# A change to a kernel

A Trainium2 kernel in raw Bass. Each change is traced through the code before it is run; then its result is given, and at the end why.

## The inputs

The reference program's inputs, by name, type and shape:

~~~text
x: float32 [256, 512]
src: int32 [4352]
dst: int32 [4352]
edge_weight: float32 [4352]
L0_gnn_W: float32 [512, 512]
L0_gnn_b: float32 [512]
L0_mix_W_qkv: float32 [512, 1536]
L0_mix_random_matrix: float32 [64, 32]
L0_mix_W_out: float32 [512, 512]
L0_mix_b_out: float32 [512]
L0_ffn_Wg: float32 [512, 8]
L0_ffn_bg: float32 [8]
L0_ffn_W1: float32 [8, 512, 64]
L0_ffn_b1: float32 [8, 64]
L0_ffn_W2: float32 [8, 64, 512]
L0_ffn_b2: float32 [8, 512]
L1_gnn_weight: float32 [512, 512]
L1_gnn_bias: float32 [512]
L1_mix_w_qkv: float32 [1536, 512]
L1_mix_b_qkv: float32 [1536]
L1_mix_w_proj: float32 [512, 512]
L1_mix_b_proj: float32 [512]
L1_mix_w_feat: float32 [256, 512]
L1_ffn_ln1_g: float32 [512]
L1_ffn_ln1_b: float32 [512]
L1_ffn_Wr: float32 [512, 64]
L1_ffn_codebook: float32 [64, 64]
L1_ffn_W1: float32 [64, 512, 64]
L1_ffn_b1: float32 [64, 64]
L1_ffn_W2: float32 [64, 64, 512]
L1_ffn_b2: float32 [64, 512]
L1_ffn_Ws1: float32 [512, 1024]
L1_ffn_bs1: float32 [1024]
L1_ffn_Ws2: float32 [1024, 512]
L1_ffn_bs2: float32 [512]
L1_ffn_ffln_g: float32 [512]
L1_ffn_ffln_b: float32 [512]
L1_ffn_Wf1: float32 [512, 64]
L1_ffn_bf1: float32 [64]
L1_ffn_Wf2: float32 [64, 512]
L1_ffn_bf2: float32 [512]
~~~

## The kernel

This version passes the check below. Parts that the changes do not touch are left out, as marked.

~~~python
from contextlib import ExitStack
import numpy as np
import concourse.bass as bass
from concourse import mybir
ALU = mybir.AluOpType
ACT = mybir.ActivationFunctionType
F32 = mybir.dt.float32
F32R = mybir.dt.float32r
F16 = mybir.dt.float16
I32 = mybir.dt.int32
U32 = mybir.dt.uint32
P = 128
T = 256
D = 512
NT = T // P
KT = D // P
EDGES = 4352
ET = EDGES // P
HEADS = 8
HD = D // HEADS
FD = HD // 2
E0 = 8
E1 = 64
DFF = 64
M1 = 256
SHARED_GROUPS = 2
GROUPS = SHARED_GROUPS + E1 * DFF // D
LN_EPS = 1e-5
NORM_EPS = 1e-6
DENOM_EPS = 1e-8
# ... lines 31 to 36 stand in the diff
SLOTS = 4
RAWS = 3
UNSPLIT = 2
V0, GNN0, OUT0, UP0, DOWN0, GNN1, K1, Q1, V1, PROJ1, FFN1 = range(11)
STATIC_AT = K1
def ffn1_blocks():
    order = [("up", 0)]
    for g in range(GROUPS):
        if g + 1 < GROUPS:
            order.append(("up", g + 1))
        order.append(("down", g))
    return order
FFN1_ORDER = ffn1_blocks()
BLOCKS = FFN1 + len(FFN1_ORDER)
# ... lines 51 to 57 left out
SM_R, SM_WG = 0, HD
SMALL = HD + KT * E0
ST_FEAT, ST_RF = 0, KT * M1
ROW_GNN0, ROW_OUT0 = 3, 4
ROW_GNN1, ROW_PROJ1, ROW_V1, ROW_SH, ROW_F2 = 0, 1, 2, 3, 4
NORMS = (("ln0", 2), ("z", 2), ("ln1", 2), ("ln2", 2), ("ln4", 2), ("ln3", 2), ("ln5", 2))
LN = (("ln0", 2), ("ln1", 2), ("ln2", 2), ("ln3", 2), ("ln5", 2))
CUTS = (("ln0", 2), ("fold", 4), ("q", 1), ("k", 1), ("v", 2), ("adj", 2), ("pr", 2), ("kv", 1), ("z", 2), ("ln1", 2),
        ("ln2", 2), ("sup", 2), ("k1", 2), ("q1", 2), ("kp", 1), ("v1", 2), ("qp", 1), ("kv1", 2), ("y1", 2),
        ("ln4", 2), ("ln5", 2))
SERIES = {
    "bn": LN, "mv": LN, "var": LN, "rstd": LN, "xn": NORMS,
    "turned": tuple(n for n in NORMS if n[0] != "ln3"), "hi": CUTS, "lo": CUTS, "affine": (("ln4", 4), ("ln5", 4)), "affine2": (("ln4", 4), ("ln5", 4)),
# ... lines 71 to 77 stand in the diff
    before = 0
    for other, times in SERIES.get(what, ()):
        if other == stage:
            return f"all_{what}", before
        before += times
    return name, 0
def nth(name, n):
    return series(name)[1] + n
def last_use(i):
    if i < FFN1:
        return (("v_done", 2), ("g_done", 2), ("o_done", 2), ("ffn0_up", 2),
                ("ffn0_out", 2), ("s_done", 2), ("k1_done", 2), ("q1_done", 2), ("v1_done", 2), ("p1_done", 2))[i]
    kind, g = FFN1_ORDER[i - FFN1]
    return f"ffn1_{kind}", 2 * g + 2
def gnn_kernel(nc, x, src, dst, ew, stream, cols, small, bg, rows0, rows1, codebook, b2_0, b2_1, wf2, out):
    with ExitStack() as ctx:
        def sb(name, shape, dt=F32):
            return ctx.enter_context(nc.sbuf_tensor(name, shape, dt))
        sems = {}
        def sem(name):
            name = series(name)[0]
            if name not in sems:
                sems[name] = ctx.enter_context(nc.semaphore(name))
            return sems[name]
        bank = [ctx.enter_context(nc.psum_tensor(f"bank{i}", [P, 512], F32)) for i in range(8)]
        raw = sb("raw", [P, RAWS, 2048])
        w_hi = [sb(f"w_hi{i}", [P, 2048], F32R) for i in range(SLOTS)]
        w_lo = [sb(f"w_lo{i}", [P, 2048], F32R) for i in range(SLOTS)]
        st_hi = sb("static_hi", [P, 2048], F32R)
        st_lo = sb("static_lo", [P, 2048], F32R)
        xs = sb("xs", [P, NT, D])
        base = sb("base", [P, NT, D])
# ... lines 110 to 117 stand in the diff
        wide_lo = sb("wide_lo", [P, 2048], F32R)
        qf_hi = sb("qf_hi", [P, 512], F32R)
        qf_lo = sb("qf_lo", [P, 512], F32R)
        kf_hi = sb("kf_hi", [P, 512], F32R)
        kf_lo = sb("kf_lo", [P, 512], F32R)
        fa = sb("fa", [P, 1024])
        fb = sb("fb", [P, 1024])
        adj_hi = sb("adj_hi", [P, 2, 512], F32R)
        adj_lo = sb("adj_lo", [P, 2, 512], F32R)
        sel = sb("sel", [P, E1 * DFF], F16)
        rows = sb("rows", [P, 5, D])
        colsb = sb("colsb", [P, COLS])
        smr = sb("small_raw", [P, SMALL])
        b2s = sb("b2s", [P, D])
        cbs = sb("cbs", [64, E1])
        bgs = sb("bgs", [P, E0])
        ident = sb("ident", [P, P])
        iota = sb("iota", [P, T])
        blockmask = sb("blockmask", [P, 256])
        edge_i = sb("edge_i", [P, 2, ET], I32)
        edge_f = sb("edge_f", [P, 2, ET])
# ... lines 139 to 145 stand in the diff
        warm = sb("warm", [P, 2])
        st = sb("bnst", [P, NT, 6])
        mv = sb("mv", [P, NT, 2])
        ve = sb("ve", [P, NT])
# ... lines 150 to 156 stand in the diff
        nrm = sb("nrm", [P, 2, 8])
        rden = sb("rden", [P, 2, 8])
        lg = sb("logits", [P, NT, E1])
        pe_ = sb("expl", [P, NT, E0])
        top = sb("top", [P, NT, 8])
        topi = sb("topi", [P, NT, 8], U32)
        topf = sb("topf", [P, NT, 8])
        wk = sb("wk", [P, NT, 8])
        comb = sb("comb", [P, NT, P])
        comb2 = xn[:, 1, 0:NT * P].rearrange("p (n e) -> p n e", n=NT)
        combT = blockmask
        combT16 = iota[:, 0:T // 2].bitcast(F16)
        rT = xn[0:64, 0, 0:T]
        iota2 = smr[:, 0:64].bitcast(F16)
        deg = sb("deg", [P, NT])
        degr = sb("degr", [P, NT])
        block = ctx.enter_context(nc.Block())
        hots = (adj_hi[:, :, :].rearrange("p a b -> p (a b)"), adj_lo[:, :, :].rearrange("p a b -> p (a b)"),
                pr_hi[:, :], pr_lo[:, :])
        def flat(t):
            return t[:, :, :].rearrange("p a b -> p (a b)")
        def f32(ap):
            return ap.bitcast(F32)
        def tile_of(t, tt):
# ... lines 181 to 186 stand in the diff
        def _(sp):
            sp.dma_start(edge_i[:, 0, :], src).then_inc(sem("src_in"), 16)
            for tt in range(NT):
                sp.dma_start(xs[:, tt, :], x[tt * P:(tt + 1) * P, :]).then_inc(sem(f"x{tt}_in"), 16)
            def load(r):
                if r >= RAWS + UNSPLIT:
                    sp.wait_ge(sem("raw_used"), r - RAWS - UNSPLIT + 1)
                elif r >= RAWS:
                    sp.wait_ge(sem("fold_done"), nth("fold_done", 2 * (r - RAWS) + 2))
                sp.dma_start(raw[:, r % RAWS, :], stream[r]).then_inc(sem(f"raw_in{r % RAWS}"), 16)
            sp.dma_start(smr[:, :], small).then_inc(sem("small_in"), 16)
            load(0)
            sp.dma_start(bgs[:, :], bg[0, :].partition_broadcast(P)).then_inc(sem("bg_in"), 16)
# ... lines 200 to 218 left out
        def _(pool):
# ... lines 220 to 233 left out
            pool.iota(blockmask[:, :], [[1, 4], [0, HD]], 0, 0,
# ... lines 235 to 238 left out
            for tt in range(NT):
                pool.wait_ge(sem(f"x{tt}_in"), 16)
                pool.tensor_tensor(base[:, tt, :], xs[:, tt, :], rows[:, ROW_OUT0, :],
                                   ALU.add).then_inc(sem("base0"), 1)
            for tt in range(NT):
                pool.wait_ge(sem("base0"), tt + 1)
                pool.tensor_tensor(base[:, tt, :], base[:, tt, :], rows[:, ROW_GNN0, :],
                                   ALU.add).then_inc(sem("base0"), 1)
            def base1():
                pool.wait_ge(sem("rows1_in"), 16)
                for n, row in enumerate((ROW_GNN1, ROW_PROJ1)):
                    for tt in range(NT):
# ... lines 251 to 254 left out
                        pool.tensor_tensor(base[:, tt, :], (base if n else xs)[:, tt, :], rows[:, row, :],
                                           ALU.add).then_inc(sem("base1"), 1)
            def base2():
                pool.wait_ge(sem("rows2_in"), 16)
                for tt in range(NT):
                    pool.wait_ge(sem("ln3_xn"), nth("ln3_xn", tt + 1))
                    pool.tensor_tensor(base[:, tt, :], xs[:, tt, :], fa[:, tt * D:(tt + 1) * D],
                                       ALU.add).then_inc(sem("base2"), 1)
                for tt in range(NT):
                    pool.wait_ge(sem("base2"), tt + 1)
                    pool.tensor_tensor(base[:, tt, :], base[:, tt, :], rows[:, ROW_F2, :],
                                       ALU.add).then_inc(sem("base2"), 1)
            def low(i):
                pool.wait_ge(sem("hi_cut"), i + 1)
                pool.tensor_tensor(w_lo[i % SLOTS][:, :], raw[:, raw_index(i) % RAWS, :],
                                   f32(w_hi[i % SLOTS][:, :]), ALU.subtract).then_inc(sem("raw_used"), 1)
            def low_static():
                pool.wait_ge(sem("static_hi_cut"), 1)
                pool.tensor_tensor(st_lo[:, :], raw[:, RAW_STATIC % RAWS, :], f32(st_hi[:, :]),
                                   ALU.subtract).then_inc(sem("raw_used"), 1)
            for i in range(BLOCKS):
# ... lines 276 to 293 left out
                low(i)
            rsqrt("ln5")
            for tt in range(NT):
                pool.wait_ge(sem("hmoe"), tt + 1)
                pool.wait_ge(sem("base2"), 4)
                pool.tensor_tensor(base[:, tt, :], base[:, tt, :], fa[:, tt * D:(tt + 1) * D],
                                   ALU.add).then_inc(sem("base3"), 1)
# ... lines 301 to 303 left out
        def _(pe):
            def mm3(o, a_hi, a_lo, b_hi, b_lo, first, last):
                pe.matmul(o, a_hi, b_hi, start=first, stop=False)
                pe.matmul(o, a_hi, b_lo, start=False, stop=False)
                return pe.matmul(o, a_lo, b_hi, start=False, stop=last)
# ... lines 309 to 329 left out
            def tokens_out(tag, banks, i, tt, kts=range(KT)):
                weights_ready(pe, i)
                for kt in kts:
                    a = slice(kt * T + tt * P, kt * T + (tt + 1) * P)
                    b = slice(kt * D, (kt + 1) * D)
                    ins = mm3(bank[banks[tt]][:, :], xT_hi[:, a], xT_lo[:, a], w_hi[i % SLOTS][:, b],
# ... lines 336 to 351 left out
            def fold(n, m):
                pe.wait_ge(sem("small_in"), 16)
                pe.wait_ge(sem(f"raw_in{n}"), 16)
                for kt in range(KT):
                    a = slice(kt * D + m * P, kt * D + (m + 1) * P)
                    o = bank[2 + 2 * n + m // 2][:, (m % 2) * T + kt * HD:(m % 2) * T + (kt + 1) * HD]
                    ins = pe.matmul(o, raw[:, n, a], smr[:, SM_R:SM_R + HD], start=True, stop=True)
                if m % 2 == 1:
                    ins.then_inc(sem("fold_done"), 1)
            def query(m):
                pe.wait_ge(sem("ln0_lo"), nth("ln0_lo", 2))
                pe.wait_ge(sem("fold_lo"), nth("fold_lo", 2))
                for kt in range(KT):
                    a = slice(kt * 512 + m * P, kt * 512 + (m + 1) * P)
                    b = slice(kt * T, (kt + 1) * T)
                    ins = mm3(bank[2][:, m * T:(m + 1) * T], wide_hi[:, a], wide_lo[:, a], xT_hi[:, b], xT_lo[:, b],
# ... lines 368 to 370 left out
            def key(tt):
                pe.wait_ge(sem("fold_lo"), nth("fold_lo", 4))
                for kt in range(KT):
                    a = slice(kt * T + tt * P, kt * T + (tt + 1) * P)
                    b = slice(kt * 512 + T, kt * 512 + 2 * T)
                    ins = mm3(bank[3][:, tt * T:(tt + 1) * T], xT_hi[:, a], xT_lo[:, a], wide_hi[:, b],
# ... lines 377 to 388 left out
            for j in range(ET):
                edges(j)
                if j in (TURN_AT, TURN_AT + 1):
                    turn("ln0", j - TURN_AT)
                if FOLD_AT <= j < FOLD_AT + 2 * KT:
                    fold((j - FOLD_AT) // KT, (j - FOLD_AT) % KT)
                if j in (QUERY_AT, QUERY_AT + 1):
                    query(j - QUERY_AT)
                if j in (KEY_AT, KEY_AT + 1):
                    key(j - KEY_AT)
                if VALUE_AT <= j < VALUE_AT + NT * KT:
                    tokens_out("v_done", (4, 5), V0, (j - VALUE_AT) // KT, ((j - VALUE_AT) % KT,))
                if GNN_AT <= j < GNN_AT + NT * KT:
                    tokens_out("g_done", (6, 7), GNN0, (j - GNN_AT) // KT, ((j - GNN_AT) % KT,))
            pe.wait_ge(sem("k_lo"), nth("k_lo", 1))
# ... lines 404 to 418 stand in the diff
                    a = slice(part * T + tt * P, part * T + (tt + 1) * P)
                    b = slice(h * D, (h + 1) * D)
                    ins = mm3(bank[tt][:, :], adj_hi[:, h, a], adj_lo[:, h, a], pr_hi[:, b], pr_lo[:, b],
                              h == 0, h == 1)
                ins.then_inc(sem(tag), 1)
            keep_clock(6, 4, w_hi[OUT0 % SLOTS][:, :])
            pe.wait_ge(sem("pr_lo"), nth("pr_lo", 2))
# ... lines 426 to 433 stand in the diff
                for m in range(2):
                    a = slice(m * T + tt * P, m * T + (tt + 1) * P)
                    ins = mm3(bank[3][:, 64 + 8 * tt + 4 * m:68 + 8 * tt + 4 * m], qf_hi[:, a], qf_lo[:, a],
                              ks_hi[:, m, :], ks_lo[:, m, :], True, True)
            ins.then_inc(sem("norms_done"), 1)
            for tt in range(NT):
                for m in range(2):
                    a = slice(m * T + tt * P, m * T + (tt + 1) * P)
                    b = slice(m * 256, (m + 1) * 256)
                    ins = mm3(bank[4 + tt][:, b], qf_hi[:, a], qf_lo[:, a], xT_hi[:, b], xT_lo[:, b], True, True)
                ins.then_inc(sem("z_done"), 1)
            weights_ready(pe, OUT0)
            for tt in range(NT):
                turn("z", tt)
            for tt in range(NT):
                tokens_after("o_done", bank[2 + tt][:, :], OUT0, tt, v_hi, v_lo, "z")
# ... lines 450 to 457 left out
            def up_part(tag, i, g, j, mm):
                for kt in range(KT):
                    a = slice(kt * D + (2 * j + mm) * P, kt * D + (2 * j + mm + 1) * P)
                    b = slice(kt * T, (kt + 1) * T)
                    ins = mm3(bank[2 + j][:, mm * T:(mm + 1) * T], w_hi[i % SLOTS][:, a],
# ... lines 463 to 476 left out
            def down_part(i, g, tt, m, first):
                a = slice((g % 2) * 1024 + m * T + tt * P, (g % 2) * 1024 + m * T + (tt + 1) * P)
                b = slice(m * D, (m + 1) * D)
                return mm3(bank[tt][:, :], wide_hi[:, a], wide_lo[:, a], w_hi[i % SLOTS][:, b],
# ... lines 481 to 502 left out
            for tt in range(NT):
                turn("ln1", tt)
                keep_clock(4, 0, adj_hi[:, 0, :])
                pe.wait_ge(sem("ln1_full"), tt + 1)
                for kt in range(KT):
                    a = slice(kt * T + tt * P, kt * T + (tt + 1) * P)
                    b = slice(SM_WG + kt * E0, SM_WG + (kt + 1) * E0)
                    ins = pe.matmul(bank[4][:, 8 + tt * 8:16 + tt * 8], fb[:, a], smr[:, b], start=(kt == 0),
# ... lines 511 to 530 left out
            def turned_out(tag, banks, i):
                weights_ready(pe, i)
                for m in range(KT):
                    for kt in range(KT):
                        a = slice(kt * D + m * P, kt * D + (m + 1) * P)
                        b = slice(kt * T, (kt + 1) * T)
                        ins = mm3(bank[banks[m // 2]][:, (m % 2) * T:(m % 2 + 1) * T], w_hi[i % SLOTS][:, a],
# ... lines 538 to 542 left out
            def features(n, name, b):
                pe.wait_ge(sem(f"{name}_lo"), nth(f"{name}_lo", 2))
                for tt in range(NT):
                    for kt in range(KT):
                        a = slice(n * 1024 + kt * T + tt * P, n * 1024 + kt * T + (tt + 1) * P)
                        f = slice(ST_FEAT + kt * M1, ST_FEAT + (kt + 1) * M1)
                        ins = mm3(bank[b][:, tt * M1:(tt + 1) * M1], wide_hi[:, a], wide_lo[:, a], st_hi[:, f],
                                  st_lo[:, f], kt == 0, kt == KT - 1)
                ins.then_inc(sem(f"{name}_feat"), 1)
            def norms(name, sq, c):
                pe.wait_ge(sem(f"{name}_sum"), 2)
                for tt in range(NT):
                    ins = pe.matmul(bank[7][:, c + tt:c + tt + 1], sq[:, tt * P:(tt + 1) * P], ones32[:, 0:1],
# ... lines 556 to 567 left out
            for tt in range(NT):
                pe.wait_ge(sem("qp"), tt + 1)
                for m in range(2):
                    ins = pe.transpose(bank[3][:, m * T + tt * P:m * T + (tt + 1) * P],
                                       fb[:, tt * M1 + m * P:tt * M1 + (m + 1) * P], ident[:, :])
            ins.then_inc(sem("qp_turned"), 1)
            pe.wait_ge(sem("q1_nb"), 1)
            pe.wait_ge(sem("kp_lo"), nth("kp_lo", 1))
            pe.wait_ge(sem("v1_lo"), nth("v1_lo", 2))
            for m in range(2):
                for tt in range(NT):
                    a = slice(tt * M1 + m * P, tt * M1 + (m + 1) * P)
                    b = slice(tt * D, (tt + 1) * D)
# ... lines 581 to 591 stand in the diff
            pe.wait_ge(sem("kv1_lo"), nth("kv1_lo", 2))
            for kt in range(KT):
                for m in range(2):
                    a = slice(m * D + kt * P, m * D + (kt + 1) * P)
                    b = slice(m * T, (m + 1) * T)
                    ins = mm3(bank[4 + kt // 2][:, (kt % 2) * T:(kt % 2 + 1) * T], xT_hi[:, a], xT_lo[:, a],
# ... lines 598 to 610 stand in the diff
                parts = [(v_hi[:, kt * T + tt * P:kt * T + (tt + 1) * P], v_lo[:, kt * T + tt * P:kt * T + (tt + 1) * P],
                          w_hi[PROJ1 % SLOTS][:, kt * D:(kt + 1) * D], w_lo[PROJ1 % SLOTS][:, kt * D:(kt + 1) * D])
                         for kt in range(KT)]
                grouped(bank[2 + tt][:, :], parts, "a", "y1_lo", 2).then_inc(sem("p1_done"), 1)
            def router_and_f(tag, b, t0, t1, split, n):
                pe.wait_ge(sem(f"{split}_hi"), nth(f"{split}_hi", n))
                parts = [(st_hi[:, ST_RF + kt * P:ST_RF + (kt + 1) * P], st_lo[:, ST_RF + kt * P:ST_RF + (kt + 1) * P],
                          xT_hi[:, kt * T + t0:kt * T + t1], xT_lo[:, kt * T + t0:kt * T + t1]) for kt in range(KT)]
                grouped(bank[b][:, t0:t1], parts, "b", f"{split}_lo", n).then_inc(sem(tag), 1)
            for tt in range(NT):
                turn("ln4", tt, True)
                keep_clock((10, 8)[tt], 0, st_hi[:, :])
            router_and_f("r_done", 4, 0, T, "ln4", 2)
# ... lines 624 to 656 left out
            for tt in range(NT):
                pe.wait_ge(sem("f1_silu"), tt + 1)
                pe.matmul(bank[6 + tt][:, :], fb[64:P, tt * P:(tt + 1) * P], b2s[64:P, :], start=True,
                          stop=True).then_inc(sem("f2_done"), 1)
        @block.scalar
        def _(act):
# ... lines 663 to 677 left out
            def high(tag, o, i, wait, n, scale=1.0):
                act.wait_ge(sem(wait), nth(wait, n))
                act.activation(o, i, ACT.Copy, scale=scale).then_inc(sem(f"{tag}_hi"), 1)
            def high_turned(tag, o, tt):
                high(tag, tile_of(o, tt), tile_of_bank(6 + tt), f"{tag}_turned", tt + 1)
            def affine_high(tag, g, b, tt):
                act.wait_ge(sem(f"{tag}_turned"), nth(f"{tag}_turned", tt + 1))
                for kt in range(KT // 2, KT):
                    act.activation(fb[:, kt * T + tt * P:kt * T + (tt + 1) * P],
# ... lines 687 to 689 left out
                high(tag, tile_of(xT_hi, tt), tile_of(fb, tt), f"{tag}_affine", 2 * tt + 2)
            def high_fold(n, h):
                high("fold", folded(wide_hi, n, h), bank[2 + 2 * n + h][:, :].rearrange("p (m c) -> p m c", m=2),
# ... lines 693 to 697 left out
            for j in range(ET):
# ... lines 699 to 702 left out
                if j in (4, 5):
                    high_turned("ln0", xT_hi, j - 4)
                if j in (8, 10, 12, 14):
                    high_fold((j - 8) // 4, (j - 8) // 2 % 2)
                if j in (9, 15, 21, 26):
                    high_block((9, 15, 21, 26).index(j))
                if j == 17:
                    elu_exp("q", fa[:, 0:512], fa[:, 512:1024])
                if j == 19:
                    high("q", qf_hi[:, :], fb[:, 0:512], "q_f", 1)
                if j == 20:
                    elu_exp("k", fb[:, 512:1024], xn[:, 0, :])
                if j == 22:
# ... lines 716 to 722 stand in the diff
                high("adj", adj_hi[:, h, :], bank[h][:, :], "hot_used", ET)
            for tt in range(NT):
                high("pr", pr_hi[:, tt * D:(tt + 1) * D], bank[6 + tt][:, :], "g_done", tt + 1)
            high("kv", xT_hi[:, 0:512], fb[:, 0:512], "kv_f", 2)
            high_block(5)
            high_static()
            for tt in range(NT):
                high_turned("z", v_hi, tt)
            for tt in range(NT):
                act.wait_ge(sem("ln1_turned"), nth("ln1_turned", tt + 1))
                act.activation(tile_of(fb, tt), tile_of_bank(6 + tt), ACT.Copy).then_inc(sem("ln1_full"), 1)
                high_turned("ln1", xT_hi, tt)
            for tt in range(NT):
# ... lines 736 to 755 left out
            for tt in range(NT):
                high("sup", pr_hi[:, tt * D:(tt + 1) * D], bank[tt][:, :], "s_done", tt + 1)
            for name, n, f, sq in (("k1", 0, fa, flat(xn)), ("q1", 1, fb, fa)):
                for h in range(2):
                    a = slice(h * 512, (h + 1) * 512)
                    high(name, wide_hi[:, n * 1024 + h * 512:n * 1024 + (h + 1) * 512], f[:, a], f"{name}_f",
# ... lines 762 to 770 left out
            for tt in range(NT):
                act.wait_ge(sem("k1_feat"), 1)
                act.activation(fb[:, 512 + tt * M1:512 + (tt + 1) * M1], bank[6][:, tt * M1:(tt + 1) * M1], ACT.Exp,
                               bias=nrm[:, 0, tt:tt + 1]).then_inc(sem("kp"), 1)
            high("kp", kf_hi[:, :], fb[:, 512:1024], "kp", 2, M1 ** -0.5)
# ... lines 776 to 778 left out
            for tt in range(NT):
                act.activation(fb[:, tt * M1:(tt + 1) * M1], bank[2][:, tt * M1:(tt + 1) * M1], ACT.Exp,
                               bias=nrm[:, 1, tt:tt + 1]).then_inc(sem("qp"), 1)
            for tt in range(NT):
                high("v1", v_hi[:, tt * D:(tt + 1) * D], xn[:, tt, :], "v1_f", tt + 1)
            high_block(12)
            high("qp", qf_hi[:, :], bank[3][:, :], "qp_turned", 1, M1 ** -0.5)
            for m in range(2):
                high("kv1", xT_hi[:, m * D:(m + 1) * D], bank[(6, 2)[m]][:, :], "kv1_done", m + 1)
            for h in range(2):
                high("y1", v_hi[:, h * 512:(h + 1) * 512], bank[4 + h][:, :], "y1_turned", h + 1)
# ... lines 790 to 807 left out
            for tt in range(NT):
                a = slice(tt * P, (tt + 1) * P)
                act.wait_ge(sem("f1_done"), tt + 1)
                act.activation(fb[64:P, a], bank[2 + tt][64:P, a], ACT.Silu,
                               bias=colsb[64:P, COL_BF1:COL_BF1 + 1]).then_inc(sem("f1_silu"), 1)
        @block.vector
        def _(dve):
            def stats(tag, tile, tt, event, n):
# ... lines 816 to 820 left out
                if tag == "ln3":
                    dve.tensor_scalar(ve2[:, tt:tt + 1], mv[:, tt, 1:2], 1.0 + LN_EPS, LN_EPS * LN_EPS, ALU.mult,
                                      ALU.add).then_inc(sem("normed_var"), 1)
                dve.tensor_scalar(ve[:, tt:tt + 1], mv[:, tt, 1:2], LN_EPS, None, ALU.add)\
                   .then_inc(sem(f"{tag}_var"), 1)
            def normalize(tag, tile, tt, out):
                dve.wait_ge(sem(f"{tag}_rstd"), nth(f"{tag}_rstd", tt + 1))
                dve.tensor_scalar(out, tile, mv[:, tt, 0:1], rstd[:, tt:tt + 1], ALU.subtract,
                                  ALU.mult).then_inc(sem(f"{tag}_xn"), 1)
            def low(tag, o, i, hi, n=1):
                dve.wait_ge(sem(f"{tag}_hi"), nth(f"{tag}_hi", n))
                dve.tensor_tensor(o, i, f32(hi), ALU.subtract).then_inc(sem(f"{tag}_lo"), 1)
            def low_turned(tag, lo, hi, tt):
                low(tag, tile_of(lo, tt), tile_of_bank(6 + tt), tile_of(hi, tt), tt + 1)
            x_tiles = [xs[:, tt, :] for tt in range(NT)]
            xn_tiles = [xn[:, tt, :] for tt in range(NT)]
# ... lines 837 to 843 stand in the diff
            dve.memset(pcol[64:P, 3:4], 1.0 / LO_SCALE).then_inc(sem("pcol_made"), 1)
            dve.wait_ge(sem("src_in"), 16)
            dve.wait_ge(sem("dst_in"), 16)
            dve.tensor_copy(edge_f[:, :, :], edge_i[:, :, :]).then_inc(sem("edges"), 1)
            dve.wait_ge(sem("ew_in"), 16)
            dve.tensor_copy(ew_hi[:, :], ewf[:, :]).then_inc(sem("ew_cut"), 1)
            dve.wait_ge(sem("ew_cut"), 1)
            dve.tensor_tensor(ew_lo[:, :], ewf[:, :], f32(ew_hi[:, :]), ALU.subtract).then_inc(sem("ew_cut"), 1)
            dve.wait_ge(sem("edges"), 1)
            dve.wait_ge(sem("ew_cut"), 2)
            dve.wait_ge(sem("iota_made"), 1)
            def low_fold(n, h):
                low("fold", folded(wide_lo, n, h), bank[2 + 2 * n + h][:, :].rearrange("p (m c) -> p m c", m=2),
                    folded(wide_hi, n, h), 2 * n + h + 1)
            for j in range(ET):
# ... lines 859 to 864 left out
                dve.tensor_scalar(hot[:, 3 * T:4 * T], iota[:, :], s, ew_lo[:, j:j + 1], ALU.is_equal,
                                  ALU.mult).then_inc(sem("hot"), 1)
# ... lines 867 to 877 left out
                if j == 18:
                    dve.wait_ge(sem("q_exp"), 1)
                    dve.scalar_tensor_tensor(out=fb[:, 0:512], in0=bank[2][:, :], scalar=0.0, in1=fa[:, 512:1024],
                                             op0=ALU.max, op1=ALU.add).then_inc(sem("q_f"), 1)
                if j == 19:
                    dve.wait_ge(sem("k_done"), nth("k_done", 1))
                    dve.tensor_scalar(fb[:, 512:1024], bank[3][:, :], 0.0, None, ALU.min).then_inc(sem("k_min"), 1)
                if j == 20:
                    low("q", qf_lo[:, :], fb[:, 0:512], qf_hi[:, :])
                if j == 21:
                    dve.wait_ge(sem("k_exp"), 1)
                    dve.scalar_tensor_tensor(out=xn[:, 1, :], in0=bank[3][:, :], scalar=0.0, in1=xn[:, 0, :],
                                             op0=ALU.max, op1=ALU.add).then_inc(sem("k_f"), 1)
                if j == 23:
# ... lines 892 to 898 stand in the diff
                    dve.tensor_scalar(blockmask[:, :], blockmask[:, :], pcol[:, 1:2], None,
                                      ALU.is_equal).then_inc(sem("blockmask"), 1)
                if j == 30:
                    dve.wait_ge(sem("pidx_made"), 1)
                    dve.tensor_copy(pcol[0:64, 2:3], pcol[0:64, 0:1])
                    dve.wait_ge(sem("experts_made"), 1)
                    dve.tensor_scalar(pcol[64:P, 2:3], pcol[64:P, 0:1], -64.0, None, ALU.add).then_inc(sem("pmod"), 1)
                    dve.wait_ge(sem("pmod"), 1)
                    dve.tensor_scalar(sel[:, :], sel[:, :], pcol[:, 2:3], pcol[:, 3:4], ALU.is_equal,
                                      ALU.mult).then_inc(sem("sel_made"), 1)
            for h in range(2):
                low("adj", adj_lo[:, h, :], bank[h][:, :], adj_hi[:, h, :], h + 1)
            for tt in range(NT):
                low("pr", pr_lo[:, tt * D:(tt + 1) * D], bank[6 + tt][:, :], pr_hi[:, tt * D:(tt + 1) * D], tt + 1)
            dve.wait_ge(sem("kv_done"), nth("kv_done", 1))
# ... lines 914 to 925 stand in the diff
            dve.wait_ge(sem("ks_hi"), nth("ks_hi", 1))
            dve.tensor_tensor(ks_lo[:, :, :], ksb[:, :, :], f32(ks_hi[:, :, :]), ALU.subtract)
            low("kv", xT_lo[:, 0:512], fb[:, 0:512], xT_hi[:, 0:512])
            dve.wait_ge(sem("k_lo"), nth("k_lo", 1))
            dve.wait_ge(sem("agg0_done"), nth("agg0_done", 2))
            dve.tensor_copy(deg[:, :], bank[7][:, 0:4:2]).then_inc(sem("deg"), 1)
            dve.wait_ge(sem("deg"), 1)
            dve.reciprocal(degr[:, :], deg[:, :]).then_inc(sem("degr"), 1)
            dve.wait_ge(sem("norms_done"), 1)
            dve.tensor_scalar(nrm[:, :, :], bank[3][:, 64:80].rearrange("p (t h) -> p t h", t=NT), NORM_EPS, None,
                              ALU.add).then_inc(sem("nrm"), 1)
            dve.wait_ge(sem("nrm"), 1)
            dve.reciprocal(rden[:, :, :], nrm[:, :, :]).then_inc(sem("rden"), 1)
            dve.wait_ge(sem("rden"), 1)
            for tt in range(NT):
                dve.wait_ge(sem("z_done"), nth("z_done", tt + 1))
                dve.tensor_tensor(xn[:, tt, :].rearrange("p (h f) -> p h f", h=HEADS),
                                  bank[4 + tt][:, :].rearrange("p (h f) -> p h f", h=HEADS),
                                  rden[:, tt, :].unsqueeze(2).to_broadcast([P, HEADS, HD]),
                                  ALU.mult).then_inc(sem("z_xn"), 1)
            for tt in range(NT):
                low_turned("z", v_lo, v_hi, tt)
            dve.wait_ge(sem("degr"), 1)
            for tt in range(NT):
                dve.wait_ge(sem("agg0_done"), nth("agg0_done", tt + 1))
                dve.wait_ge(sem("base0"), NT + tt + 1)
                dve.scalar_tensor_tensor(out=base[:, tt, :], in0=bank[tt][:, :], scalar=degr[:, tt:tt + 1],
                                         in1=base[:, tt, :], op0=ALU.mult, op1=ALU.add).then_inc(sem("mixed0"), 1)
            for tt in range(NT):
                dve.wait_ge(sem("o_done"), nth("o_done", tt + 1))
                dve.wait_ge(sem("mixed0"), tt + 1)
                dve.tensor_tensor(xs[:, tt, :], bank[2 + tt][:, :], base[:, tt, :], ALU.add).then_inc(sem("x1"), 1)
                stats("ln1", x_tiles[tt], tt, "x1", tt + 1)
                if tt == 1:
                    low("ln1", tile_of(xT_lo, 0), tile_of(fb, 0), tile_of(xT_hi, 0), 1)
                normalize("ln1", x_tiles[tt], tt, xn_tiles[tt])
            low("ln1", tile_of(xT_lo, 1), tile_of(fb, 1), tile_of(xT_hi, 1), 2)
            def select(n, tt, k):
# ... lines 964 to 966 left out
                dve.tensor_scalar(wk[:, tt, 0:1], top[:, tt, 0:1], -1.0, None, ALU.mult).then_inc(sem(f"negmax{n}"), 1)
# ... lines 968 to 970 left out
            def spread_halves(n, b):
                dve.wait_ge(sem(f"comb{n}_turned"), nth(f"comb{n}_turned", 1))
                dve.tensor_scalar(combT16[64:P, :], b[64:P, 0:T], LO_SCALE, None, ALU.mult)\
# ... lines 974 to 976 left out
                dve.scalar_tensor_tensor(out=combT16[64:P, :], in0=b[64:P, 0:T], scalar=LO_SCALE,
                                         in1=combT16[64:P, :], op0=ALU.mult, op1=ALU.subtract)\
# ... lines 979 to 982 left out
            dve.tensor_tensor(lg[:, :, 0:E0], bank[4][:, 8:24].rearrange("p (t e) -> p t e", t=NT),
                              bgs[:, :].unsqueeze(1).to_broadcast([P, NT, E0]), ALU.add).then_inc(sem("lg0"), 1)
# ... lines 985 to 988 left out
            for tt in range(NT):
                dve.wait_ge(sem("sum0"), tt + 1)
                dve.reciprocal(wk[:, tt, 2:3], wk[:, tt, 1:2]).then_inc(sem("score0"), 1)
                dve.wait_ge(sem("score0"), tt + 1)
                dve.wait_ge(sem("topf0"), tt + 1)
                dve.tensor_scalar(comb[:, tt, :], iota2[:, :], topf[:, tt, 0:1], wk[:, tt, 2:3], ALU.is_equal,
                                  ALU.mult).then_inc(sem("comb0"), 1)
            spread_halves(0, bank[5])
            def hidden(tag, g, routed):
                for j in range(2):
# ... lines 999 to 1003 left out
                    if routed:
                        n = g - (SHARED_GROUPS if tag == "ffn1" else 0)
                        dve.wait_ge(sem(f"{tag}_spread"), nth(f"{tag}_spread", 2 * n + j + 1))
                        dve.tensor_tensor(fb[:, a], fa[:, a], bank[6 + j][:, :], ALU.mult)\
                           .then_inc(sem(f"{tag}_scaled"), 1)
                    else:
                        dve.tensor_scalar(fb[:, a], fa[:, a], SHARED_SCALE, None, ALU.mult)\
# ... lines 1011 to 1014 left out
                    dve.tensor_copy(wide_hi[:, o], fb[:, a]).then_inc(sem(f"{tag}_act_hi"), 1)
                    dve.wait_ge(sem(f"{tag}_act_hi"), nth(f"{tag}_act_hi", 2 * g + j + 1))
                    dve.tensor_tensor(wide_lo[:, o], fb[:, a], f32(wide_hi[:, o]), ALU.subtract)\
                       .then_inc(sem(f"{tag}_act_lo"), 1)
            hidden("ffn0", 0, True)
            for tt in range(NT):
                dve.wait_ge(sem("ffn0_out"), tt + 1)
                dve.tensor_tensor(xs[:, tt, :], bank[tt][:, :], xs[:, tt, :], ALU.add).then_inc(sem("x2"), 1)
# ... lines 1023 to 1027 left out
            for tt in range(NT):
                low("sup", pr_lo[:, tt * D:(tt + 1) * D], bank[tt][:, :], pr_hi[:, tt * D:(tt + 1) * D], tt + 1)
            dve.wait_ge(sem("cols_in"), 16)
            def negative_norms(n, name):
                dve.wait_ge(sem(f"{name}_norm"), 1)
                dve.tensor_scalar(nrm[:, n, 0:2], bank[7][:, 8 * n:8 * n + 2], -0.5, None,
                                  ALU.mult).then_inc(sem(f"{name}_nb"), 1)
            for name, n, f, sq, col in (("k1", 0, fa, flat(xn), COL_BK), ("q1", 1, fb, fa, COL_BQ)):
                for h in range(2):
                    dve.wait_ge(sem(f"{name}_done"), nth(f"{name}_done", h + 1))
                    for mm in range(2):
                        m = 2 * h + mm
                        dve.tensor_scalar(f[:, m * T:(m + 1) * T], bank[2 + 2 * n + h][:, mm * T:(mm + 1) * T],
                                          colsb[:, col + m:col + m + 1], None, ALU.add).then_inc(sem(f"{name}_f"), 1)
                for h in range(2):
                    a = slice(h * 512, (h + 1) * 512)
                    o = slice(n * 1024 + h * 512, n * 1024 + (h + 1) * 512)
                    low(name, wide_lo[:, o], f[:, a], wide_hi[:, o], h + 1)
                dve.wait_ge(sem(f"{name}_sq"), 2)
                dve.tensor_tensor(sq[:, 0:512], sq[:, 0:512], sq[:, 512:1024], ALU.add).then_inc(sem(f"{name}_sum"), 1)
                dve.wait_ge(sem(f"{name}_sum"), 1)
                dve.tensor_tensor(sq[:, 0:T], sq[:, 0:T], sq[:, T:2 * T], ALU.add).then_inc(sem(f"{name}_sum"), 1)
# ... lines 1050 to 1052 left out
            def low_scaled(tag, lo, i, hi):
                dve.wait_ge(sem(f"{tag}_hi"), nth(f"{tag}_hi", 1))
                dve.scalar_tensor_tensor(out=lo, in0=i, scalar=M1 ** -0.5, in1=f32(hi), op0=ALU.mult,
                                         op1=ALU.subtract).then_inc(sem(f"{tag}_lo"), 1)
            low_scaled("kp", kf_lo[:, :], fb[:, 512:1024], kf_hi[:, :])
            dve.wait_ge(sem("rows1_in"), 16)
            for tt in range(NT):
                dve.wait_ge(sem("v1_done"), nth("v1_done", tt + 1))
                dve.tensor_tensor(xn[:, tt, :], bank[4 + tt][:, :], rows[:, ROW_V1, :], ALU.add)\
                   .then_inc(sem("v1_f"), 1)
            for tt in range(NT):
                a = slice(tt * D, (tt + 1) * D)
                low("v1", v_lo[:, a], xn[:, tt, :], v_hi[:, a], tt + 1)
            low_scaled("qp", qf_lo[:, :], bank[3][:, :], qf_hi[:, :])
            for m in range(2):
# ... lines 1068 to 1084 stand in the diff
                dve.tensor_tensor(base[:, tt, :], bank[tt][:, :], base[:, tt, :], ALU.add).then_inc(sem("mixed1"), 1)
            dve.wait_ge(sem("denr1"), 1)
            def affine(tag, g, b, tt):
                dve.wait_ge(sem(f"{tag}_turned"), nth(f"{tag}_turned", tt + 1))
                for kt in range(KT // 2):
                    dve.tensor_scalar(fb[:, kt * T + tt * P:kt * T + (tt + 1) * P],
                                      bank[6 + tt][:, kt * P:(kt + 1) * P], colsb[:, g + kt:g + kt + 1],
                                      colsb[:, b + kt:b + kt + 1], ALU.mult, ALU.add).then_inc(sem(f"{tag}_affine"), 1)
            for tt in range(NT):
                dve.wait_ge(sem("p1_done"), nth("p1_done", tt + 1))
                dve.wait_ge(sem("mixed1"), tt + 1)
                dve.scalar_tensor_tensor(out=xs[:, tt, :], in0=bank[2 + tt][:, :], scalar=degr[:, tt:tt + 1],
                                         in1=base[:, tt, :], op0=ALU.mult, op1=ALU.add).then_inc(sem("x3"), 1)
                stats("ln3", x_tiles[tt], tt, "x3", tt + 1)
# ... lines 1099 to 1101 left out
                dve.tensor_scalar(xn[:, tt, :], xs[:, tt, :], mv[:, tt, 0:1], rstd2[:, tt:tt + 1], ALU.subtract,
                                  ALU.mult).then_inc(sem("ln4_xn"), 1)
            affine("ln4", COL_LN_G, COL_LN_B, 1)
            for tt in range(NT):
                low("ln4", tile_of(xT_lo, tt), tile_of(fb, tt), tile_of(xT_hi, tt), tt + 1)
# ... lines 1107 to 1109 left out
            dve.tensor_scalar(lg[:, :, :], bank[5][:, 0:NT * E1].rearrange("p (t e) -> p t e", t=NT), 1.0 / TEMP,
                              None, ALU.mult).then_inc(sem("lg1"), 1)
            dve.wait_ge(sem("lg1"), 1)
            for tt in range(NT):
                select(1, tt, 2)
            for tt in range(NT):
                dve.wait_ge(sem("sum1"), tt + 1)
                dve.reciprocal(wk[:, tt, 4:5], wk[:, tt, 1:2]).then_inc(sem("score1"), 1)
                dve.wait_ge(sem("score1"), tt + 1)
                dve.tensor_scalar(wk[:, tt, 5:7], wk[:, tt, 2:4], wk[:, tt, 4:5], None, ALU.mult)\
# ... lines 1120 to 1122 left out
                for k, c in enumerate((comb, comb2)):
                    dve.tensor_scalar(c[:, tt, :], iota2[:, :], topf[:, tt, k:k + 1], wk[:, tt, 5 + k:6 + k],
                                      ALU.is_equal, ALU.mult).then_inc(sem("picked"), 1)
                dve.wait_ge(sem("picked"), 2 * tt + 2)
                dve.tensor_tensor(comb[:, tt, :], comb[:, tt, :], comb2[:, tt, :], ALU.add).then_inc(sem("comb1"), 1)
# ... lines 1128 to 1132 left out
            for tt in range(NT):
                dve.wait_ge(sem("ffn1_out"), tt + 1)
                dve.scalar_tensor_tensor(out=fa_tiles[tt], in0=rows[:, ROW_SH, :], scalar=SHARED_SCALE,
                                         in1=bank[tt][:, :], op0=ALU.mult, op1=ALU.add).then_inc(sem("hmoe"), 1)
# ... lines 1137 to 1140 left out
            low("ln5", tile_of(xT_lo, 0), tile_of(fb, 0), tile_of(xT_hi, 0), 1)
            affine("ln5", COL_FF_G, COL_FF_B, 1)
            low("ln5", tile_of(xT_lo, 1), tile_of(fb, 1), tile_of(xT_hi, 1), 2)
            for tt in range(NT):
                dve.wait_ge(sem("f2_done"), tt + 1)
                dve.wait_ge(sem("base3"), tt + 1)
                dve.tensor_tensor(xs[:, tt, :], bank[6 + tt][:, :], base[:, tt, :], ALU.add).then_inc(sem("y_done"), 1)
def blocks_of(m):
    return m.reshape(KT, P, -1).transpose(1, 0, 2).reshape(P, -1)
def kernel(**inputs):
# ... lines 1151 to 1172 left out
    for at, v in ((COL_B1_0, w["L0_ffn_b1"]), (COL_LN_G, w["L1_ffn_ln1_g"]), (COL_LN_B, w["L1_ffn_ln1_b"]),
# ... lines 1174 to 1176 left out
        cols[:, at:at + v.shape[1]] = v
    cols[64:P, COL_BF1] = w["L1_ffn_bf1"]
    small = np.zeros((P, SMALL), np.float32)
    small[0:HD, 0:FD] = small[HD:P, FD:HD] = w["L0_mix_random_matrix"]
# ... lines 1181 to 1199 left out
~~~

## The check

Each version is built for the chip and then run in the instruction-level simulator with its race detector on. The run must end, and the outputs must be finite and agree with the reference within bounds. A version can fail by a data race, a semaphore race, a deadlock, NaN or inf, wrong values, a read of memory that it has not written, or a refusal by the build. The simulator fills memory that was never written with NaN and refuses most reads of bytes that still belong to an earlier tile.

## Change 1, to the kernel above

~~~diff
--- before.py
+++ after.py
@@ -31,6 +31,7 @@
 TEMP = 0.7
 SHARED_SCALE = 0.25
 LO_SCALE = 4096.0
+VW = D // 2 + 2
 HOTS = 4
 TURN_AT, FOLD_AT, QUERY_AT, KEY_AT, VALUE_AT = 1, 3, 12, 15, 17
 GNN_AT = VALUE_AT + NT * KT
@@ -71,7 +72,7 @@
     "f": (("q", 1), ("k", 1), ("kv", 2), ("k1", 4), ("q1", 4), ("v1", 2)),
     "done": (("fold", 4), ("q", 1), ("k", 1), ("v", 2), ("g", 2), ("kv", 1), ("agg0", 2), ("z", 2), ("o", 2),
              ("lg0", 1), ("s", 2), ("k1", 2), ("q1", 2), ("v1", 2), ("kv1", 2),
-             ("ksum1", 1), ("den1", 1), ("p1", 2), ("r", 1), ("lg1", 1)),
+             ("ksum1", 1), ("p1", 2), ("r", 1), ("lg1", 1)),
 }
 def series(name):
     stage, _, what = name.rpartition("_")
@@ -110,8 +111,8 @@
         xn = sb("xn", [P, NT, D])
         xT_hi = sb("xT_hi", [P, 1024], F32R)
         xT_lo = sb("xT_lo", [P, 1024], F32R)
-        v_hi = sb("v_hi", [P, 1024], F32R)
-        v_lo = sb("v_lo", [P, 1024], F32R)
+        v_hi = sb("v_hi", [P, NT * 2 * VW], F32R)
+        v_lo = sb("v_lo", [P, NT * 2 * VW], F32R)
         pr_hi = sb("proj_hi", [P, 1024], F32R)
         pr_lo = sb("proj_lo", [P, 1024], F32R)
         wide_hi = sb("wide_hi", [P, 2048], F32R)
@@ -139,7 +140,7 @@
         ewf = sb("ewf", [P, ET])
         ew_hi = sb("ew_hi", [P, ET], F32R)
         ew_lo = sb("ew_lo", [P, ET])
-        ones = sb("ones", [P, 2], F32R)
+        ones = sb("ones", [P, P], F32R)
         ones32 = sb("ones32", [P, 2])
         pcol = sb("pcol", [P, 4])
         mhalf = sb("mhalf", [P, 2])
@@ -150,7 +151,6 @@
         rstd = sb("rstd", [P, NT])
         ve2 = sb("ve2", [P, NT])
         rstd2 = sb("rstd2", [P, NT])
-        ks = sb("ks", [P, 2])
         ksb = sb("ksb", [P, 2, 4])
         ks_hi = sb("ks_hi", [P, 2, 4], F32R)
         ks_lo = sb("ks_lo", [P, 2, 4], F32R)
@@ -181,6 +181,10 @@
             return t[:, :].rearrange("p (k t) -> p k t", k=KT)[:, :, tt * P:(tt + 1) * P]
         def tile_of_bank(b):
             return bank[b][:, :].rearrange("p (k t) -> p k t", k=KT)
+        def values(t, tt, at=0, to=D // 2):
+            return t[:, 2 * tt * VW:2 * (tt + 1) * VW].rearrange("p (m c) -> p m c", m=2)[:, :, at:to]
+        def halves(b):
+            return b[:, :].rearrange("p (m c) -> p m c", m=2)
         def folded(t, n, h):
             return t[:, :].rearrange("p (m c) -> p m c", m=KT)[:, 2 * h:2 * h + 2, n * T:(n + 1) * T]
         @block.sync
@@ -404,15 +408,13 @@
             pe.wait_ge(sem("q_lo"), nth("q_lo", 1))
             pe.wait_ge(sem("v_lo"), nth("v_lo", 2))
             pe.wait_ge(sem("ones_made"), 1)
+            pe.wait_ge(sem("value_ones"), NT)
             for m in range(2):
                 for tt in range(NT):
                     a = slice(tt * T + m * P, tt * T + (m + 1) * P)
-                    b = slice(tt * D + m * 256, tt * D + (m + 1) * 256)
-                    mm3(bank[2][:, m * 256:(m + 1) * 256], kf_hi[:, a], kf_lo[:, a], v_hi[:, b], v_lo[:, b],
-                        tt == 0, tt == NT - 1)
-                    pe.matmul(bank[3][:, 2 * m:2 * m + 2], kf_hi[:, a], ones[:, :], start=(tt == 0), stop=False)
-                    ins = pe.matmul(bank[3][:, 2 * m:2 * m + 2], kf_lo[:, a], ones[:, :], start=False,
-                                    stop=(tt == NT - 1))
+                    b = slice((2 * tt + m) * VW, (2 * tt + m + 1) * VW)
+                    ins = mm3(bank[2 + m][:, 0:VW], kf_hi[:, a], kf_lo[:, a], v_hi[:, b], v_lo[:, b],
+                              tt == 0, tt == NT - 1)
             ins.then_inc(sem("kv_done"), 1)
             def aggregate(tag, part, tt):
                 for h in range(2):
@@ -426,8 +428,8 @@
             for tt in range(NT):
                 for h in range(2):
                     a = slice(tt * P, (tt + 1) * P)
-                    pe.matmul(bank[7][:, 2 * tt:2 * tt + 2], adj_hi[:, h, a], ones[:, :], start=(h == 0), stop=False)
-                    pe.matmul(bank[7][:, 2 * tt:2 * tt + 2], adj_lo[:, h, a], ones[:, :], start=False, stop=(h == 1))
+                    pe.matmul(bank[7][:, 2 * tt:2 * tt + 2], adj_hi[:, h, a], ones[:, 0:2], start=(h == 0), stop=False)
+                    pe.matmul(bank[7][:, 2 * tt:2 * tt + 2], adj_lo[:, h, a], ones[:, 0:2], start=False, stop=(h == 1))
                 aggregate("agg0_done", 0, tt)
             pe.wait_ge(sem("kv_lo"), nth("kv_lo", 1))
             for tt in range(NT):
@@ -581,11 +583,10 @@
                     ins = mm3(bank[(6, 2)[m]][:, :], kf_hi[:, a], kf_lo[:, a], v_hi[:, b], v_lo[:, b], tt == 0,
                               tt == NT - 1)
                 ins.then_inc(sem("kv1_done"), 1)
-                for tt in range(NT):
-                    a = slice(tt * M1 + m * P, tt * M1 + (m + 1) * P)
-                    pe.matmul(bank[7][:, 16 + 2 * m:18 + 2 * m], kf_hi[:, a], ones[:, :], start=(tt == 0), stop=False)
-                    ins = pe.matmul(bank[7][:, 16 + 2 * m:18 + 2 * m], kf_lo[:, a], ones[:, :], start=False,
-                                    stop=(tt == NT - 1))
+            for tt in range(NT):
+                a = slice(tt * M1, (tt + 1) * M1)
+                pe.matmul(bank[7][:, 0:M1], ones[:, :], kf_hi[:, a], start=(tt == 0), stop=False)
+                ins = pe.matmul(bank[7][:, 0:M1], ones[:, :], kf_lo[:, a], start=False, stop=(tt == NT - 1))
             ins.then_inc(sem("ksum1_done"), 1)
             aggregate("agg1_done", 1, 1)
             pe.wait_ge(sem("qp_lo"), nth("qp_lo", 1))
@@ -598,13 +599,6 @@
                               qf_hi[:, b], qf_lo[:, b], m == 0, m == 1)
                 if kt % 2 == 1:
                     ins.then_inc(sem("y1_turned"), 1)
-            pe.wait_ge(sem("ks1_lo"), nth("ks1_lo", 1))
-            for tt in range(NT):
-                for m in range(2):
-                    a = slice(m * T + tt * P, m * T + (tt + 1) * P)
-                    ins = mm3(bank[7][:, 24 + 2 * tt:26 + 2 * tt], qf_hi[:, a], qf_lo[:, a], ks_hi[:, m, 0:2],
-                              ks_lo[:, m, 0:2], m == 0, m == 1)
-            ins.then_inc(sem("den1_done"), 1)
             weights_ready(pe, PROJ1)
             pe.wait_ge(sem("y1_hi"), nth("y1_hi", 2))
             for tt in range(NT):
@@ -716,7 +710,7 @@
                     high("k", kf_hi[:, :], xn[:, 1, :], "k_f", 1)
                 if j in (24, 28):
                     tt = (j - 24) // 4
-                    high("v", v_hi[:, tt * D:(tt + 1) * D], bank[4 + tt][:, :], "v_done", tt + 1)
+                    high("v", values(v_hi, tt), halves(bank[4 + tt]), "v_done", tt + 1)
                 if j == 30:
                     high_block(4)
             for h in range(2):
@@ -837,7 +831,11 @@
             fa_tiles = [fa[:, tt * D:(tt + 1) * D] for tt in range(NT)]
             dve.memset(ones32[:, :], 1.0).then_inc(sem("ones32_made"), 1)
             dve.wait_ge(sem("ones32_made"), 1)
-            dve.tensor_copy(ones[:, :], ones32[:, :]).then_inc(sem("ones_made"), 1)
+            dve.tensor_copy(ones[:, :], ones32[:, 0:1].to_broadcast([P, P])).then_inc(sem("ones_made"), 1)
+            for tt in range(NT):
+                dve.tensor_copy(values(v_hi, tt, D // 2, VW), ones32[:, 0:1].unsqueeze(2).to_broadcast([P, 2, 2]))
+                dve.tensor_scalar(values(v_lo, tt, D // 2, VW), ones32[:, 0:1].unsqueeze(2).to_broadcast([P, 2, 2]),
+                                  0.0, None, ALU.mult).then_inc(sem("value_ones"), 1)
             for q in range(4):
                 dve.memset(pcol[32 * q:32 * q + 32, 1:2], float(q))
             dve.memset(pcol[0:64, 3:4], 1.0)
@@ -892,7 +890,7 @@
                     low("k", kf_lo[:, :], xn[:, 1, :], kf_hi[:, :])
                 if j in (25, 29):
                     tt = (j - 25) // 4
-                    low("v", v_lo[:, tt * D:(tt + 1) * D], bank[4 + tt][:, :], v_hi[:, tt * D:(tt + 1) * D], tt + 1)
+                    low("v", values(v_lo, tt), halves(bank[4 + tt]), values(v_hi, tt), tt + 1)
                 if j == 26:
                     dve.wait_ge(sem("heads_made"), 1)
                     dve.wait_ge(sem("pcol_made"), 1)
@@ -914,12 +912,10 @@
             dve.wait_ge(sem("blockmask"), 1)
             dve.wait_ge(sem("q_lo"), nth("q_lo", 1))
             for m in range(2):
-                dve.tensor_tensor(fb[:, m * 256:(m + 1) * 256], bank[2][:, m * 256:(m + 1) * 256], blockmask[:, :],
+                dve.tensor_tensor(fb[:, m * 256:(m + 1) * 256], bank[2 + m][:, 0:256], blockmask[:, :],
                                   ALU.mult).then_inc(sem("kv_f"), 1)
-            dve.tensor_copy(ks[:, :], bank[3][:, 0:4:2]).then_inc(sem("ks"), 1)
-            dve.wait_ge(sem("ks"), 1)
             for m in range(2):
-                dve.tensor_scalar(ksb[:, m, :], blockmask[:, 0:256:HD], ks[:, m:m + 1], None,
+                dve.tensor_tensor(ksb[:, m, :], blockmask[:, 0:256:HD], bank[2 + m][:, 256:257].to_broadcast([P, 4]),
                                   ALU.mult).then_inc(sem("ksb"), 1)
             dve.wait_ge(sem("ksb"), 2)
             dve.tensor_copy(ks_hi[:, :, :], ksb[:, :, :]).then_inc(sem("ks_hi"), 1)
@@ -1068,17 +1064,15 @@
                 a = slice(m * D, (m + 1) * D)
                 low("kv1", xT_lo[:, a], bank[(6, 2)[m]][:, :], xT_hi[:, a], m + 1)
             dve.wait_ge(sem("ksum1_done"), nth("ksum1_done", 1))
-            sums = bank[7][:, 16:20].rearrange("p (m c) -> p m c", m=2)
-            dve.tensor_copy(ks_hi[:, :, 0:2], sums).then_inc(sem("ks1_hi"), 1)
-            dve.wait_ge(sem("ks1_hi"), nth("ks1_hi", 1))
-            dve.tensor_tensor(ks_lo[:, :, 0:2], sums, f32(ks_hi[:, :, 0:2]), ALU.subtract).then_inc(sem("ks1_lo"), 1)
+            for tt in range(NT):
+                q = fb[:, tt * M1:(tt + 1) * M1]
+                dve.tensor_tensor_reduce(q, q, bank[7][:, 0:M1], M1 ** -0.5, DENOM_EPS, ALU.mult, ALU.add,
+                                         deg[:, tt:tt + 1]).then_inc(sem("den1"), 1)
+            dve.wait_ge(sem("den1"), 2)
+            dve.reciprocal(degr[:, :], deg[:, :]).then_inc(sem("denr1"), 1)
             for h in range(2):
                 a = slice(h * 512, (h + 1) * 512)
                 low("y1", v_lo[:, a], bank[4 + h][:, :], v_hi[:, a], h + 1)
-            dve.wait_ge(sem("den1_done"), nth("den1_done", 1))
-            dve.tensor_scalar(deg[:, :], bank[7][:, 24:28:2], DENOM_EPS, None, ALU.add).then_inc(sem("den1"), 1)
-            dve.wait_ge(sem("den1"), 1)
-            dve.reciprocal(degr[:, :], deg[:, :]).then_inc(sem("denr1"), 1)
             for tt in range(NT):
                 dve.wait_ge(sem("agg1_done"), nth("agg1_done", tt + 1))
                 dve.wait_ge(sem("base1"), 4)
~~~

### Trace

1. The hunks in order:
- Constants: `VW = D // 2 + 2` = 258.
- `SERIES`: `("den1", 1)` leaves `done`.
- SBUF: `v_hi` and `v_lo` go from 1024 to NT·2·VW = 1032 columns. `ones` grows to [P, P] and `ks` goes.
- Helpers `values` and `halves` are added beside `tile_of`.
- PE, layer 0: wait `value_ones` ≥ 2. The kv product is 258 wide in banks 2 and 3. The degree matmuls take `ones[:, 0:2]`.
- PE, layer 1: the key sum becomes ones^T · kf in `bank[7][:, 0:256]`. The `den1_done` matmuls go.
- ACT: the `v` cut goes through `values`/`halves`.
- DVE: `ones` fill, extra columns of `v_hi`/`v_lo`, the `v` low cut, kv and ksb reads, and `tensor_tensor_reduce` into `deg`.

2. Who writes the extra value columns? `values(t, tt, 256, 258)` covers 256:258 and 514:516 for tt=0, and 772:774 and 1030:1032 for tt=1. The high half gets 1.0 and the low half gets 1.0·0.0 = 0. Each trip's `tensor_copy` carries no increment, but the following `tensor_scalar` on DVE increments `value_ones`. The Trainium skill's Vector page says the next DVE op does not start until the pipe empties, unless it is not held, when it starts earlier, and warns that this is no fence for a later DVE read. The reader here is PE behind the later op's increment, with more DVE work between the copy and that increment. PE waits for 2. All four pairs are written before the read.

3. Layer 0 kv product: for m=0, tt=0, b is 0:258; for m=1, tt=0, it is 258:516; for m=1, tt=1, it is 774:1032. ACT and DVE write 256 data columns of each piece from `bank[4 + tt]` through matching [P, 2, 256] views. The output of 258 fp32 is 1032 bytes, inside one 2 KiB bank. Each bank has one group, started at tt=0 and ended at tt=1. Banks 2 and 3 held q and k, whose readers finish before `q_lo` and `k_lo`, both awaited.

4. Does the normaliser at `bank[3][:, 64:80]` overwrite kv for m=1 too soon? PE waits for `kv_lo`. DVE issues the `kv_f` multiplies, the `ksb` reads of column 256 and the ks cuts before the `kv_lo` subtraction, and waits on `ksb` and `ks_hi` on the way. Those reads are complete. The `ksb` operation has one SBUF and one PSUM tensor input, which is legal for VectorE. Closed.

5. Layer 1 key sum: `ones` [128,128] is stationary and `kf_hi[:, tt*256:(tt+1)*256]` is moving, so each output partition gets the sum over tokens for 256 features. The group starts at tt=0 and ends with the low product at tt=1. Bank 7 held the norms in columns 0:2 and 8:10; their DVE reader completes `q1_nb`, which PE awaits. The output occupies 1 KiB of the bank.

6. Denominator: `q = fb[:, tt*M1:(tt+1)*M1]` is the unscaled exponential. The reduction supplies scale M1^-0.5 and DENOM_EPS, matching the old scaled `qf` product plus epsilon. It writes over `q` in place. PE's transposes of `fb` precede `qp_turned`, then `qp_hi`, then the DVE `qp` low cut, so those reads are over. `den1` reaches 2 before the reciprocal. The removed `den1_done` wait guarded only the removed matmuls, and `x3` still follows `denr1`. Closed.

7. What else addresses the widened tensors? Layer 1 uses flat slices: `v_hi[:, tt * D:(tt + 1) * D]` and `v_hi[:, h * 512:(h + 1) * 512]` are written, and `PROJ1` reads `kt * T + tt * P`. The extra eight columns do not disturb those. The z path differs: `high_turned("z", v_hi, tt)` and `low_turned("z", v_lo, v_hi, tt)` go through `tile_of`, which is `t[:, :].rearrange("p (k t) -> p k t", k=KT)`. With 1024 columns the step was 256. With 1032 it is 258, which divides evenly, so nothing refuses it.

8. Written ranges for z:
- tt=0: 0:128, 258:386, 516:644, 774:902.
- tt=1: 128:256, 386:514, 644:772, 902:1030.
The consumer is `tokens_after("o_done", bank[2 + tt][:, :], OUT0, tt, v_hi, v_lo, "z")`, whose body is left out. Every printed token product in this layout, `tokens_out` and the PROJ1 parts included, slices at `kt * T + tt * P` with T = 256. On that convention tt=0 reads 0:128, 256:384, 512:640 and 768:896. At kt=1 every lane is shifted by two, with 256:258 holding the old ones. The shift is four at kt=2 and six at kt=3. The output projection then mixes features of different tokens: finite but wrong on every schedule.

9. Does the same misplacement break an ordering? Token tile 0's read 512:640 meets tile 1's write 386:514 in columns 512 and 513. Its read 768:896 meets tile 1's write 644:772 in 768:772. Before, the two tiles' columns were disjoint, so a wait for z's first cut was enough for tile 0. ACT writes tile 1 after `z_turned` 2, and PE performs both turns before its first `tokens_after`. From then on ACT's second z write, and DVE's second z low write, are ordered with PE's tile 0 read only by a wait for count 2. `tokens_after` receives `tt` and the split name, and per-tile cuts are counted with `tt + 1` elsewhere. With that count, nothing orders PE's read of columns 512:514 and 768:772 against the tile 1 writes. The deciding wait is in the omitted body.

10. Is uninitialised memory involved? The columns read in 0:1024 were all filled by the layer 0 values or the added pairs, so NaN is not expected. The last column that z writes is 1029, inside 1032, so there is no out-of-bounds access.

11. Weighing: the new reductions, banks and ones columns hold. The unchanged `tile_of` on a 1032-column tensor gives a step of 258 against a printed reading convention of 256. Wrong output values follow on every schedule under that convention, but they show only at the final comparison. The cross-tile overlap in `v_hi` and `v_lo` would be reported earlier, during the run, if the omitted wait is per tile. The forecast is an unordered read and write on `v_hi`/`v_lo` in the z projection, with wrong values as the close second.

Verdict before the run: it fails with a data race (chance of passing: 6 in 100).

### Result

The version failed with a data race.

~~~text
RaceCondition: Single-core race (core 0)
WRITE(v_hi) without proper synchronization with prior op READ(v_hi) which is PE instruction #360, but this WRITE is only synchronized with PE instructions through #354.
Prior Instruction I-754 :  PE Matmult out=[dt.float32@bank2_set:[[512, 128], [1, 512]]] in=[dt.float32r@w_lo2_set+1024:[[2048, 128], [1, 512]], dt.float32r@v_hi_set+512:[[1032, 128], [1, 128]]] start_tensor_calc=False stop_tensor_calc=False tile_size=(128, 128) tile_position=(0, 0) 
Current Instruction I-2283 : ACT Activation wait:S[all_turned]>=4 out=[dt.float32r@v_hi_set+128:[[1032, 128], [258, 4], [1, 128]]] in=[dt.float32@bank7_set:[[512, 128], [1, 512]], 0, 1, 0] func=ActivationFunctionType.Copy  update:S[all_hi]++1
~~~

## Trying a fix

Steps 7 to 9 found it: the ACT write at `v_hi_set+128`, step 258, covers 386:514 and meets PE's read 512:640 in 512:514. `tile_of` must keep 256-column blocks within the first `KT * T` columns, which also mends z's `v_lo` and leaves `values` alone.

~~~diff
--- before.py
+++ after.py
@@ -179,5 +179,5 @@
             return ap.bitcast(F32)
         def tile_of(t, tt):
-            return t[:, :].rearrange("p (k t) -> p k t", k=KT)[:, :, tt * P:(tt + 1) * P]
+            return t[:, 0:KT * T].rearrange("p (k t) -> p k t", k=KT)[:, :, tt * P:(tt + 1) * P]
         def tile_of_bank(b):
             return bank[b][:, :].rearrange("p (k t) -> p k t", k=KT)
~~~

With step 256 again, tile 1's z write covers 128:256, 384:512, 640:768 and 896:1024, disjoint from every tile 0 read, and each read finds its own features. The other printed users of `tile_of` have 1024 columns and do not change. The later denominator was never reached: its in-place `tensor_tensor_reduce`, its epsilon as initial value and bank 7's reuse could hide a second fault. The traced waits and arithmetic there favour a pass. Chance of passing: 84 in 100.

The patched version passed the check.

The run confirms that the one-line patch removes the reported race and meets the reference in the simulator; the patched version was not run on a chip. It cures the fault: the repaired step changes where z's values land and adds no wait. No part of the change is given up. The forecast's "each read finds its own features" rests on the left-out body of `tokens_after`. The denominator hunk passed only together with the rest.

## Why change 1 failed

The rule comes from the message: a write must be ordered after an earlier read of the same bytes. Before the change the two tiles' columns were disjoint, so these accesses needed no such order.

A chip would be harmed too: by the printed writes, and a reader step of 256 that the message shows only at kt=2, each block at kt ≥ 1 sits 2, 4 or 6 columns from where it is read, so the projection mixes features of different tokens even when perfectly ordered (not run).

The trace in hindsight. Step 7 decided it, by finding that `tile_of` steps by 258 on the widened tensors. Step 9 followed it to the overlap, naming columns 512 and 513. Recounted, the ranges of steps 8 and 9 hold.

Step 8 rested on the layout convention of other products, and step 9 on the wait inside the left-out body of `tokens_after`. The message settles the `v_hi_set+512` read for kt=2 and the missing order. It does not name the other overlap, 768:772.

The second effect, misplaced values, was masked by the race and never shown by a run of its own; the patched version does not have it. The simulator pass gives no objection to the other hunks, but settles nothing about a chip.

To carry over. When a buffer is widened for one use, check every helper that derives its step from the buffer's full width, and compare its column ranges, tile by tile, with the readers' fixed offsets and with what their semaphores order.
